# Gated recurrence, relative-position attention, tanh recurrence and top-two expert feed-forward

A Trainium2 kernel in raw Bass, and a series of changes to it. Each change is traced through the code, then its result is given.

Three blocks run in turn: a gated recurrence over 128 steps that also makes the relative scores, attention with the output transposes, and a block that joins a second tanh recurrence to routing and the expert layers. In the last block `chunks` walks eight chunks of `TC = 16` steps. The tensor and scalar engines alternate on the recurrence through `s_r` and `s_h2`, while the previous chunk is routed: the tensor engine forms logits, state rows and positions in PSUM banks, the vector engine chooses experts and slots, and the pool engine scatters rows to `xg_dram`. `over_tiles` then carries 71 tiles of 128 rows through the expert layers, and SP loads the tiles, adds padding and writes the combined output. Hand-written semaphores order the engines, counting finished steps, chunks, links or tiles, or DMA completions in sixteens.

## The inputs

The reference program's inputs, by name, type and shape:

~~~text
x: float32 [32, 128, 128]
cond_1024: float32 [32, 128]
L0_cond_W: float32 [128, 256]
L0_cond_b: float32 [128]
L0_cond_alpha: float32 [128]
L0_attn_Wq: float32 [128, 128]
L0_attn_bq: float32 [128]
L0_attn_Wk: float32 [128, 128]
L0_attn_bk: float32 [128]
L0_attn_Wv: float32 [128, 128]
L0_attn_bv: float32 [128]
L0_attn_Wo: float32 [128, 128]
L0_attn_bo: float32 [128]
L0_attn_rel_k_emb: float32 [257, 8]
L0_attn_rel_v_emb: float32 [257, 8]
L0_cond2_Wx: float32 [128, 128]
L0_cond2_Wh: float32 [128, 128]
L0_cond2_b: float32 [128]
L0_ffn_router_w: float32 [8, 128]
L0_ffn_expert_w1: float32 [8, 512, 128]
L0_ffn_expert_b1: float32 [8, 512]
L0_ffn_expert_w2: float32 [8, 128, 512]
L0_ffn_expert_b2: float32 [8, 128]
~~~

## The kernel

This version passes the check below. Parts that the changes do not touch are left out, as marked.

~~~python
from contextlib import ExitStack
import concourse.bass as bass
from concourse import mybir
F32 = mybir.dt.float32
U32 = mybir.dt.uint32
I32 = mybir.dt.int32
ALU = mybir.AluOpType
ACT = mybir.ActivationFunctionType
AX = mybir.AxisListType
P = 128
B = 32
T = 128
D = 128
H = 16
DH = D // H
QUAD = 4
NHG = H // QUAD
BANK = 512
E = 8
FF = 512
FC = FF // P
TC = BANK // B
NCH = T // TC
JT = BANK // P
GB = 4
NG = B // GB
N = B * T
NT = N // P
CAP = N + P
NS = 71
NULL = NS - 2 * N // P
MT = NT + 1
REL = 2 * T - 1
LOWEST = -3.0e38
def build(nc, a):
    with ExitStack() as ctx:
        def sb(name, shape, dt=F32):
            return ctx.enter_context(nc.sbuf_tensor(name, shape, dt))
        def sem(name):
            return ctx.enter_context(nc.semaphore(name))
        s2_dram = nc.dram_tensor("s2_scratch", (H * B, T, T), F32).ap()
# ... lines 42 to 54 left out
        OT = q_all[:].rearrange("p b t -> p (b t)").rearrange("p (t b) -> p t b", b=B)
        xT = k_all[:].rearrange("p b t -> p (b t)").rearrange("p (t b) -> p t b", b=B)
        TOT = hs[:].rearrange("p t b -> p (t b)").rearrange("p (b h d) -> p b h d", h=H, d=DH)
        att = ctx.enter_context(ExitStack())
        def sba(name, shape, dt=F32):
            return att.enter_context(nc.sbuf_tensor(name, shape, dt))
        KB = [sba(f"KB{i}", [P, QUAD, QUAD, T]) for i in range(2)]
        HH = H // 2
        RING = 4
# ... lines 64 to 67 left out
        def sbs(name, shape, dt=F32):
            return scan.enter_context(nc.sbuf_tensor(name, shape, dt))
# ... lines 70 to 75 left out
        RK = sbs("RK", [P, REL])
        QD = [sbs(f"QD{i}", [P, QUAD, QUAD, B]) for i in range(3)]
        SETS = 4
        stage = [sbs(f"s2stage{i}", [P, NHG, QUAD, T]) for i in range(SETS)]
        banks = ctx.enter_context(nc.psum_tensor("banks", [P, 8 * BANK], F32))
# ... lines 81 to 109 left out
        VG = B // 4
        parts = ((0, 1), (1, 3), (3, 4))
        PARTS = len(parts)
        NQ = T // QUAD
        LATE = 9
        def state(t):
            return hs[:, t, :] if t >= 0 else h0[:]
        def relk_window(j, t):
            return RK[32 * j:32 * j + 32, T - 1 - t:2 * T - 1 - t]
# ... lines 119 to 126 left out
        def values(pe, g, bank):
            for j in range(4):
                mm = pe.matmul(ps[bank][:, j * D:(j + 1) * D], hs[:, :, 4 * g + j], wv[:], start=True, stop=True)
            mm.then_inc(s_vps, 1)
        def copy_values(dve, g, bank):
            dve.wait_ge(s_vps, g + 1)
# ... lines 133 to 135 left out
        def quad(G):
            return slice(QUAD * G, QUAD * G + QUAD)
        with nc.Block() as block:
            @block.sync
            def _(sp):
                for dst, src in ((wz[:], a["wz"]), (wh[:], a["wh"]), (h0[:], a["condT"]), (cols[:], a["cols"])):
                    sp.dma_start(dst, src).then_inc(s_scan_in, 16)
                sp.dma_start(xT1[:, 0:TC, :], a["xT"][:, 0:TC, :]).then_inc(s_x[0], 16)
                sp.dma_start(xz[0][:], a["xz"][:, 0:TC]).then_inc(s_xz[0], 16)
                sp.dma_start(RK[:], a["rk"]).then_inc(s_att_in, 16)
                for dst, src in ((mask[:], a["mask"]), (wq[:], a["wq"]), (wk[:], a["wk"])):
                    sp.dma_start(dst, src).then_inc(s_att_in, 16)
                sp.dma_start(xT1[:, TC:, :], a["xT"][:, TC:, :]).then_inc(s_x[1], 16)
                sp.dma_start(xz[1][:], a["xz"][:, TC:2 * TC]).then_inc(s_xz[1], 16)
                win = bass.AP(a["relv"].tensor, 0, [[DH, P], [1, T * DH]])
                sp.dma_start(relv[:].rearrange("p q d -> p (q d)"), win).then_inc(s_late, 16)
                for dst, src in ((wv[:], a["wv"]), (wo[:], a["wo"]), (wx2[:], a["wx2"]), (wh2[:], a["wh2"]),
                                 (wod[:], a["wod"]), (hc[:], a["condT"]), (ident[:], a["ident"]), (bv_bc[:], a["bv"].partition_broadcast(P))):
                    sp.dma_start(dst, src).then_inc(s_late, 16)
                for G in range(NQ):
                    m = (G + 1) // QUAD
                    if (G + 1) % QUAD == 0 and 1 <= m < NCH - 1:
                        sp.wait_ge(s_pre, m * TC)
                        sp.dma_start(xz[(m + 1) % 2][:], a["xz"][:, (m + 1) * TC:(m + 2) * TC])\
                          .then_inc(s_xz[(m + 1) % 2], 16)
                    if G < NQ - 2:
                        sp.wait_ge(s_s2c, PARTS * (G + 1))
                    else:
                        sp.wait_ge(s_s2e, 2 * (G - NQ + 3))
                    sp.dma_start(s2_out[:, :, quad(G), :], stage[G % SETS][:]).then_inc(s_s2w[G % SETS], 16)
                for s in range(SETS):
                    sp.wait_ge(s_s2w[s], 16 * (NQ // SETS))
                for U in range(RING // 2):
                    load_relative(sp, U)
                sp.wait_ge(s_late, 16 * LATE)
            @block.tensor
            def _(pe):
                pe.wait_ge(s_scan_in, 16 * 4)
                def column_products(bank, lo, hi, w, moving, first, last):
                    for c in range(QUAD):
                        at = slice(32 * c, 32 * c + 32)
                        mm = pe.matmul(ps[bank][at, lo:hi], w[:, at], moving, start=first, stop=last,
                                       tile_position=(0, 32 * c), skip_group_check=True)
                    return mm
# ... lines 180 to 195 left out
                def scores(t):
# ... lines 197 to 208 left out
                    if tl == QUAD - 1:
                        mm.then_inc(s_s2, 1)
                input_sums(0)
                for t in range(T):
                    SG, k = t // QUAD, t % QUAD
                    G = SG - 2
                    if t:
                        pe.wait_ge(s_h, t)
                    column_products(SG % 2, k * B, (k + 1) * B, wh, state(t - 1), False, True).then_inc(s_gpre, 1)
                    if k == 0 and SG >= 1:
                        query_sums(SG - 1)
# ... lines 220 to 245 left out
            def _(act):
                act.preload_act_table_set("sigmoid_and_others")
                act.wait_ge(s_scan_in, 16 * 4)
                act.wait_ge(s_leak, 1)
                act.activation(gl[:, :, 1], h0[:], ACT.Copy, scale=leak[:, 0:1])
                def copy_keys(G):
                    act.wait_ge(s_kps, G + 1)
                    act.activation(k_all[:, :, quad(G)].rearrange("p b t -> p t b"),
                                   ps[3][:, 0:QUAD * B].rearrange("p (t b) -> p t b", b=B), ACT.Identity,
                                   bias=cols[:, 3:4]).then_inc(s_kf, 1)
                for t in range(T):
                    SG, k = t // QUAD, t % QUAD
                    act.wait_ge(s_gpre, t + 1)
                    act.activation(gl[:, :, 0], ps[SG % 2][:, k * B:(k + 1) * B], ACT.Sigmoid, bias=cols[:, 0:1])\
                       .then_inc(s_gate, 1)
                    act.wait_ge(s_pre, t + 1)
                    act.activation(hs[:, t, :], pre[:, :, 1], ACT.Tanh).then_inc(s_h, 1)
                    if t + 1 < T:
                        act.wait_ge(s_h, t + 1)
                        act.activation(gl[:, :, 1], hs[:, t, :], ACT.Copy, scale=leak[:, 0:1])
                    if k == 0 and SG >= 2:
                        copy_keys(SG - 2)
                def copy_last(G):
                    act.wait_ge(s_s2, G + 1)
                    act.wait_ge(s_s2w[G % SETS], 16 * (G // SETS))
                    for j in (2, 3):
                        op = act.activation(stage[G % SETS][:, j].rearrange("p q k -> p (q k)"), ps[4 + j][:], ACT.Copy)
                    op.then_inc(s_s2e, 1)
                copy_keys(NQ - 2)
                copy_last(NQ - 2)
                copy_keys(NQ - 1)
                copy_last(NQ - 1)
                act.wait_ge(s_kf, NQ)
                act.wait_ge(s_kz, 2)
                load_keys(act, 0)
                act.preload_act_table_set("exp_and_others")
                load_keys(act, 1)
            @block.vector
            def _(dve):
# ... lines 285 to 299 left out
                for t in range(T):
                    SG, k = t // QUAD, t % QUAD
                    G = SG - 2
                    if t % TC == 0:
                        dve.wait_ge(s_xz[t // TC % 2], 16 * (t // TC // 2 + 1))
                    dve.wait_ge(s_gate, t + 1)
                    dve.tensor_tensor_scan(pre[:].rearrange("p b x -> p (b x)"),
# ... lines 307 to 336 left out
            def _(pool):
                pool.memset(V9[:, :, :, DH:], 1.0)
                for i in range(2):
                    pool.memset(KB[i][:], 0.0).then_inc(s_kz, 1)
                pool.wait_ge(s_att_in, 16 * 4)
                def block_queries(G):
                    pool.wait_ge(s_qf, G + 1)
                    if G >= 3:
                        pool.wait_ge(s_s2, G - 2)
                    for h in range(QUAD if G < NQ - 1 else 2):
                        t = QUAD * (G + 1) + 1 + h // 2
                        if h % 2 == 0 and t < T:
                            pool.wait_ge(s_pre, t + 1)
                        op = pool.tensor_scalar(QD[G % 3][:, :, h, :], q_all[:, :, quad(G)].rearrange("p b t -> p t b"),
                                                mask[:, h:h + 1], None, ALU.mult)
                    op.then_inc(s_qd, 1)
                for G in range(NQ):
                    block_queries(G)
        scan.close()
        def column_products(pe, bank, lo, hi, w, moving, first=True, last=True):
            for c in range(QUAD):
                at = slice(32 * c, 32 * c + 32)
                mm = pe.matmul(ps[bank][at, lo:hi], w[:, at], moving, start=first, stop=last,
                               tile_position=(0, 32 * c), skip_group_check=True)
            return mm
# ... lines 362 to 364 left out
        with ExitStack() as st4:
            def sb4(name, shape, dt=F32):
                return st4.enter_context(nc.sbuf_tensor(name, shape, dt))
            UG = 2 * GB
            NU = NG * UG
            LEAD = 3
            PAIRS = B // 2
            QL = 32
            QJ = T // QL
            JOBS = 4
            JOB_AT = (1, 2, 3, 4)
            PIECE_AT = (5, 6, 8, 9)
            LAST_PIECE_AT = (5, 6, 7, 7)
            QPJ = QL // JOBS
            GBH = GB * H
            PT = [sb4(f"PT{i}", [P, GBH // 2, T // 2 + 1, 2, 2]) for i in range(2)]
# ... lines 381 to 414 left out
            def bank6_jobs(S):
                return max(0, (S - 1) // 2) + relative_jobs(S, 1)
            def w1_copied(b):
                return bank6_jobs(2 * b + 2) + 1
# ... lines 419 to 421 left out
            with nc.Block() as block:
                @block.sync
                def _(sp):
                    for U in range(RING // 2, NU):
                        if U >= RING:
                            sp.wait_ge(s_add, U - RING + 1)
                        load_relative(sp, U)
                        if U % UG == UG // 2 and 0 < U // UG < NG - 1:
                            sp.wait_ge(s_s1, UG * (U // UG))
                            load_keys(sp, U // UG + 1)
                    for i in range(2):
                        sp.wait_ge(s_kb[i], NG // 2 * 16 * QUAD)
                    sp.dma_start(xT[:], a["xT"]).then_inc(s_xb, 16)
                    sp.wait_ge(s_xb, 16)
# ... lines 436 to 477 left out
                def _(pe):
                    def content_scores(b):
# ... lines 480 to 484 left out
                        for j in range(QUAD):
# ... lines 486 to 488 left out
                            if j % 2:
                                mm.then_inc(s_s1, 1)
                    def turn_scores(U):
                        pe.wait_ge(s_sub, U + 1)
                        for x in range(2):
# ... lines 494 to 496 left out
                            for j in range(4):
                                mm = pe.transpose(blocked[:, j // 2, j % 2], sc[U % RING][:, 4 * x + j, :], ident[:])
                            mm.then_inc(s_tr, 1)
                    def value_product(b):
                        S = 2 * b + 2
# ... lines 502 to 508 left out
                        for h in range(H):
                            i, j = h // QJ, h % QJ
                            bh = b % GB * H + h
                            mm = pe.matmul(ps[6][32 * j:32 * j + DH + 1, i * T:(i + 1) * T], V9[:, b, h, :],
                                           PT[b // GB % 2][:, bh // 2, 0:T // 2, bh % 2, :], start=True, stop=True,
                                           tile_position=(0, 32 * j))
                        mm.then_inc(s_w1, 1)
                    def relative_product(g, k, bank):
                        for ql in range(k * QPJ, (k + 1) * QPJ):
                            for j in range(QJ):
                                q = QL * j + ql
                                mm = pe.matmul(ps[bank][32 * j:32 * j + DH, ql % QPJ * GBH:(ql % QPJ + 1) * GBH],
                                               relv[:, T - 1 - q, :], PT[g % 2][:, :, q // 2, :, q % 2],
                                               start=True, stop=True, tile_position=(0, 32 * j))
                        mm.then_inc(s_w2, 1)
                    def turn_values(b):
                        pe.wait_ge(s_e6, w1_copied(b))
# ... lines 526 to 530 left out
                        for i in range(4):
                            mm = pe.transpose(ps[7][:, i * T:(i + 1) * T], w1e[:, i * T:(i + 1) * T], ident[:])
                        mm.then_inc(s_w1t, 1)
                    content_scores(0)
                    values(pe, VG // 2, 7)
# ... lines 536 to 565 left out
                    for c in range(NG):
                        if c >= 4:
                            pe.wait_ge(s_otd if c % 2 else s_ot, c // 2 - 1)
                        turned = ps[4 + c % 4][:].rearrange("p (t b) -> p b t", b=GB)
                        for j in range(GB):
                            mm = pe.transpose(turned[:, j], TOT[:, GB * c + j].rearrange("p h d -> p (h d)"), ident[:])
                        mm.then_inc(s_tt, 1)
                    pe.wait_ge(s_otd, NG // 2)
                    pe.wait_ge(s_ot, NG // 2)
                    inputs_of_scan2(pe, 0, wf, OT, 0, TC, False).then_inc(s_in, 1)
                @block.vector
                def _(dve):
# ... lines 578 to 631 left out
                def _(act):
                    def numerators(U):
                        g, u = U // UG, U % UG
                        pairs = PT[g % 2][:, :, 0:T // 2].rearrange("p a q h x -> p a (q h x)")
                        if u == 0 and g >= 2:
                            act.wait_ge(s_w2, JOBS * (g - 1))
                        for x in range(2):
                            act.wait_ge(s_tr, 2 * U + x + 1)
                            act.activation(pairs[:, 2 * (2 * u + x):2 * (2 * u + x) + 2],
                                           ps[4 + x][:].rearrange("p (a r) -> p a r", a=2), ACT.Exp,
                                           scale=DH ** -0.5).then_inc(s_exp, 1)
                    def copy_relative(g, k, bank, done):
                        act.wait_ge(s_w2, JOBS * g + k + 1)
                        if k == 0 and g >= 1:
                            act.wait_ge(s_w2t, GB * g)
                        act.activation(w2e[:, :, k * QPJ:(k + 1) * QPJ],
                                       ps[bank][:].rearrange("p (q n) -> p n q", n=GBH), ACT.Copy).then_inc(done, 1)
                    for S in range(NU + 1):
                        g, s = S // UG, S % UG
                        if S < NU:
                            numerators(S)
                        if S >= 2 and S % 2 == 0:
                            b = (S - 2) // 2
                            act.wait_ge(s_w1, b + 1)
                            if b:
                                act.wait_ge(s_w1t, b)
                            act.activation(w1e[:], ps[6][:], ACT.Copy).then_inc(s_e6, 1)
                        if 1 <= g < NG and s in JOB_AT:
                            copy_relative(g - 1, JOB_AT.index(s), 6 if s % 2 else 7, s_e6 if s % 2 else s_e7)
                    for k in range(JOBS):
                        copy_relative(NG - 1, k, k, s_e2)
                    for c in range(0, NG, 2):
                        act.wait_ge(s_tt, c + 1)
                        act.activation(OT[:, :, GB * c:GB * (c + 1)], ps[4 + c % 4][:].rearrange("p (t b) -> p t b", b=GB),
                                       ACT.Copy).then_inc(s_ot, 1)
        att.close()
        SEG = NCH * E
        x1r = sb("x1r", [P, NT, D])
        xg_dram = nc.dram_tensor("expert_inputs", (E * CAP + NULL * P, D + 1), F32).ap()
        yg_dram = nc.dram_tensor("expert_outputs", (2 * N + (E + NULL) * P, D), F32).ap()
# ... lines 672 to 726 left out
        s_v = sem("routing_chain")
        s_ea = sem("router_shift_ready")
        s_eb = sem("router_exp_ready")
        s_sel = sem("choices_ready")
        s_pos = sem("positions_ready")
        s_slot = sem("rows_and_slots_ready")
        s_sc = [sem(f"rows_scattered{i}") for i in range(2)]
        s_slotf = sem("slot_numbers_ready")
        s_init = sem("routing_start_values_set")
        s_tab = sem("tile_table_ready")
        s_end = sem("expert_ends_ready")
        s_val = sem("tile_values_ready")
        s_row = sem("tile_values_in_rows")
        s_fill = sem("padding_scattered")
        WEIGHTS_IN = 2 * 16 * E
        VLINKS = 20
        RX = 8
        CA = 4
        NA = 3 * RX
        NB = NS - NA
        ALINKS = 7
        TLINKS = 16
        SPREAD = 2 * RX
        assert NA <= (2 * CA * BANK - E * (P - 1)) // P and NB >= 2 * N // P + E - 1 - NA
        def tiles_until(c):
            return 2 * (max(c, CA - 1) + 1) * BANK // P + E - 1
        def before(m, j):
            return h2[m % 2][:, j - 1, :] if j else h2[1 - m % 2][:, TC - 1, :] if m else hc[:]
        def chunks(step):
            for m in range(NCH + 1):
                step(m, m < NCH, m >= 1)
        xr = [sb(f"xr{i}", [P, D + 1]) for i in range(RX)]
        yr = [sb(f"yr{i}", [P, D]) for i in range(RX)]
        xt = [sb(f"xt{i}", [P, P]) for i in range(2)]
        w1b = [sb(f"w1b{i}", [P, FF + FC]) for i in range(2)]
        w2b = [sb(f"w2b{i}", [P, FC * D + D]) for i in range(2)]
        hid = [sb(f"hid{i}", [P, FC, P]) for i in range(2)]
        s_xr = [sem(f"tile_rows_loaded{i}") for i in range(RX)]
        s_ys = [sem(f"tile_outputs_scattered{i}") for i in range(RX)]
        s_tx = sem("tile_transposed")
        s_xt = sem("tile_columns_ready")
        s_w1 = sem("first_weights_ready")
        s_up = sem("hidden_sums_ready")
        s_hid = sem("hidden_ready")
        s_dn = sem("output_sums_ready")
        s_yr = sem("tile_outputs_ready")
        s_w2r = sem("second_weights_ready")
        s_tpass = sem("gpsimd_tile_wait_passed")
        def over_tiles(eng, step, late=None):
            for i in range(SPREAD // RX):
                for k in range(RX):
                    step(i, k, i * RX + k, True, True)
            if late:
                late()
            with eng.Fori(SPREAD // RX, NS // RX) as i:
                for k in range(RX):
                    step(i, k, i * RX + k, True, True)
            for k in range(RX - 1):
                i = NS // RX
                step(i, k, i * RX + k, k < RX - 2, k < RX - 3)
        RY = 4
        yb = [sb(f"yb{i}", [P, 2, JT, D]) for i in range(RY)]
        s_yb = [sem(f"expert_outputs_loaded{i}") for i in range(RY)]
        s_o0 = sem("first_choice_added")
        s_sum = sem("chunk_summed")
        s_out = sem("output_written")
        COMBINE = 44
        def loaded_behind(c):
            return max(tiles_until(c) - 1 + RX, COMBINE + 2 + 2 * c)
        def stored_behind(c):
            return COMBINE + JT * (c + 1) + RX - 2
        assert all(COMBINE + JT * c >= loaded_behind(c) - RX + 6 for c in range(NCH - 1))
        def fill(eng, e):
            end = eng.value_load(ends[0:1, e:e + 1], min_val=0, max_val=E * CAP - P)
            eng.dma_start(xg_dram[bass.ds(end, P), :], pad[:, e, :]).then_inc(s_fill, 16)
        with nc.Block() as block:
            @block.sync
            def _(sp):
                sp.dma_start(packed[:], a["packed"]).then_inc(s_rin, 16)
                sp.dma_start(x1r[:], a["xrow"]).then_inc(s_xrow, 16)
                sp.wait_ge(s_pad, 1)
                sp.dma_start(xg_dram[E * CAP:, :].rearrange("(n p) w -> p n w", p=P), pad[:, E:, :]).then_inc(s_null, 16)
                sp.wait_ge(s_null, 16)
                for e in range(E):
                    sp.wait_ge(s_h2, (e // 2 + 1) * TC + 1)
                    sp.dma_start(w1a[:, e], a["w1b1"][:, e]).then_inc(s_win, 16)
                    sp.dma_start(w2all[:, e], a["w2b2"][:, e]).then_inc(s_win, 16)
                sp.wait_ge(s_win, WEIGHTS_IN)
                sp.wait_ge(s_tab, ALINKS)
                for o in range(2):
                    sp.wait_ge(s_sc[o], CA // 2 * 16 * 2 * JT)
                def load(t):
                    i, k = t // RX, t % RX
                    first = sp.value_load(tab[0:1, 1, t:t + 1], min_val=0, max_val=E * CAP + (NULL - 1) * P)
                    if i:
                        sp.wait_ge(s_ys[k], i * 16)
                    sp.dma_start(xr[k][:], xg_dram[bass.ds(first, P), :]).then_inc(s_xr[k], 16)
                yin = yg_dram[0:2 * N, :].rearrange("(x c p j) d -> c x p j d", x=2, j=JT, p=P)
                rows_out = a["out"].rearrange("(c p j) d -> c p j d", j=JT, p=P)
                def load_outputs(c):
                    if c >= RY:
                        sp.wait_ge(s_sum, c - RY + 1)
                    for x in range(2):
                        sp.dma_start(yb[c % RY][:, x], yin[c, x]).then_inc(s_yb[c % RY], 16)
                def store(c, sums, lo=0, hi=JT):
                    sp.wait_ge(s_sum, sums)
                    sp.dma_start(rows_out[c][:, lo:hi], x1r[:, c * JT + lo:c * JT + hi, :]).then_inc(s_out, 16)
                for t in range(NS):
                    if t == NA:
                        sp.wait_ge(s_fill, 16 * E)
                        for o in range(2):
                            sp.wait_ge(s_sc[o], NCH // 2 * 16 * 2 * JT)
                        sp.wait_ge(s_tab, TLINKS)
                    load(t)
                    if t == SPREAD:
                        sp.wait_ge(s_end, 1)
                    if SPREAD <= t < SPREAD + E:
                        fill(sp, t - SPREAD)
                    for c in range(NCH - 1):
                        if t == loaded_behind(c):
                            load_outputs(c)
                        if t == stored_behind(c):
                            store(c, c + 1)
                for c in range(NCH - 1):
                    if stored_behind(c) >= NS and COMBINE + JT * (c + 1) < NS:
                        store(c, c + 1)
                for k in range(RX):
                    sp.wait_ge(s_ys[k], 16 * (NS // RX + (k < NS % RX)))
                load_outputs(NCH - 1)
                for c in range(NCH - 1):
                    if COMBINE + JT * (c + 1) >= NS:
                        store(c, c + 1)
                store(NCH - 1, NCH, 0, JT // 2)
                store(NCH - 1, NCH + 1, JT // 2, JT)
                sp.wait_ge(s_out, 16 * (NCH + 1))
            @block.tensor
            def _(pe):
                def step(m, scan_on, route_on):
                    r, o = m % 2, 1 - m % 2
                    if not scan_on:
                        pe.wait_ge(s_h2, T + 1)
                    if m == 1:
                        pe.wait_ge(s_rin, 16)
                        pe.wait_ge(s_init, 1)
                    for j in range(TC):
                        if scan_on:
                            t = m * TC + j
                            pe.wait_ge(s_h2, t + 1)
                            column_products(pe, r, j * B, (j + 1) * B, wh2, before(m, j), False, True).then_inc(s_r, 1)
                            if 6 <= j < 10 and m + 1 < NCH:
                                inputs_of_scan2(pe, m + 1, wx2, xT, 4 * (j - 6), 4, True)
                            if 11 <= j < 15 and m + 1 < NCH:
                                inputs_of_scan2(pe, m + 1, wf, OT, 4 * (j - 11), 4, False)
                            if j in (0, 1, 10, 15):
                                k = (0, 1, 10, 15).index(j)
                                if k == 0 and m >= 2:
                                    pe.wait_ge(s_x1r, m - 1)
                                outputs = OT[:, m * TC + 4 * k:m * TC + 4 * k + 4, :].rearrange("p t b -> p (t b)")
                                mm = column_products(pe, 6 - m % 2, k * P, (k + 1) * P, outputs, wo[:])
                                if k == JT - 1:
                                    mm.then_inc(s_y, 1)
                        if not route_on:
                            continue
                        c = m - 1
                        at_lg, at_rt = (2, 3) if scan_on else (7, 6)
                        def logits(k):
                            mm = column_products(pe, at_lg, k * E, (k + 1) * E, tile(k), rwT[:])
                            if k == JT - 1:
                                mm.then_inc(s_lg, 1)
                        def rows_of(k):
                            mm = column_products(pe, at_rt, k * P, (k + 1) * P, tile(k), ident[:])
                            if k == JT - 1:
                                mm.then_inc(s_rt, 1)
                        def tile(k):
                            return h2[o][:].rearrange("p t b -> p (t b)")[:, k * P:(k + 1) * P]
                        if j == 2:
                            pe.wait_ge(s_slot, c + 1)
                        if 2 <= j < 2 + JT:
                            if scan_on:
                                logits(j - 2)
                                rows_of(j - 2)
                            elif j == 2:
                                for k in range(JT):
                                    logits(k)
                                for k in range(JT):
                                    rows_of(k)
                        if j == 10 and scan_on:
                            positions(c, 4, 0)
                        if j == 13 and scan_on and c == CA + 1:
                            table_rows(0)
                def positions(c, bank, lo):
                    pe.wait_ge(s_sel, c + 1)
                    chosen = both[:].rearrange("p j e -> p (j e)")
                    column_products(pe, bank, lo, lo + JT * E, upper, chosen)
                    column_products(pe, bank, lo + JT * E, lo + 2 * JT * E, ones, chosen).then_inc(s_pos, 1)
                def table_rows(n):
                    pe.wait_ge(s_val, n + 1)
                    pe.matmul(ps[7][0:32, P:3 * P], ones[:, 0:32], spread[:].rearrange("p v s -> p (v s)"), start=True,
                              stop=True, tile_position=(0, 0), skip_group_check=True).then_inc(s_row, 1)
                chunks(step)
                pe.sem_inc(s_up, 2)
                pe.sem_inc(s_dn, 2)
                def turn(i, k, s):
                    pe.wait_ge(s_xr[k % RX], i * 16 + 16)
                    pe.wait_ge(s_xt, s + 1)
                    pe.transpose(ps[k % 2][:, 0:P], xr[k % RX][:, 0:D], ident[:]).then_inc(s_tx, 1)
                def up(k, s):
                    pe.wait_ge(s_xt, s + 3)
                    pe.wait_ge(s_w1, s + 1)
                    pe.wait_ge(s_hid, s + 1)
                    for f in range(FC):
                        mm = pe.matmul(ps[2 + k % 2][:, f * P:(f + 1) * P], w1b[k % 2][:, f * P:(f + 1) * P], xt[k % 2][:],
                                       start=True, stop=True)
                    mm.then_inc(s_up, 1)
                turn(0, 0, 0)
                turn(0, 1, 1)
                up(0, 0)
                def step(i, k, s, has_next, has_second):
                    if has_second:
                        turn(i + (k + 2) // RX, k + 2, s + 2)
                    if has_next:
                        up(k + 1, s + 1)
                    if isinstance(s, int) and s == 4:
                        positions(NCH - 1, 7, JT * E)
                    if isinstance(s, int) and s == 12:
                        table_rows(1)
                    pe.wait_ge(s_hid, s + 3)
                    pe.wait_ge(s_w2r, s + 1)
                    pe.wait_ge(s_yr, s + 1)
                    for f in range(FC):
                        mm = pe.matmul(ps[4 + k % 2][:, 0:D], hid[k % 2][:, f, :], w2b[k % 2][:, f * D:(f + 1) * D],
                                       start=(f == 0), stop=(f == FC - 1))
                    mm.then_inc(s_dn, 1)
                over_tiles(pe, step)
            @block.scalar
            def _(act):
                act.sem_inc(s_h2, 1)
                def step(m, scan_on, route_on):
                    r = m % 2
                    for j in range(TC):
                        if scan_on:
                            t = m * TC + j
                            act.wait_ge(s_r, t + 1)
                            act.activation(h2[r][:, j, :], ps[r][:, j * B:(j + 1) * B], ACT.Tanh,
                                           bias=bias2[:]).then_inc(s_h2, 1)
                        if route_on and scan_on and j == 9:
                            act.wait_ge(s_ea, m)
                            act.activation(ex[:], lg[:], ACT.Exp).then_inc(s_eb, 1)
                chunks(step)
                act.preload_act_table_set("gelu_and_others")
                act.wait_ge(s_tab, ALINKS)
                act.wait_ge(s_win, WEIGHTS_IN)
                act.sem_inc(s_hid, 2)
                def gelu(k, s):
                    act.wait_ge(s_up, s + 3)
                    act.wait_ge(s_dn, s + 1)
                    for f in range(FC):
                        op = act.activation(hid[k % 2][:, f, :], ps[2 + k % 2][:, f * P:(f + 1) * P], ACT.Gelu,
                                            bias=w1b[k % 2][:, FF + f:FF + f + 1])
                    op.then_inc(s_hid, 1)
                def weights(k, s):
                    e = act.value_load(tab[0:1, 0, bass.ds(s, 1)], min_val=0, max_val=E - 1)
                    act.wait_ge(s_hid, s + 1)
                    act.wait_ge(s_up, s + 1)
                    act.activation(w1b[k % 2][:].unsqueeze(1), w1a[:, bass.ds(e, 1), :], ACT.Copy).then_inc(s_w1, 1)
                weights(0, 0)
                weights(1, 1)
                gelu(0, 0)
                def step(i, k, s, has_next, has_second):
                    if has_second:
                        weights(k, s + 2)
                    if has_next:
                        gelu(k + 1, s + 1)
                def late():
                    act.wait_ge(s_tab, TLINKS)
                over_tiles(act, step, late)
                act.preload_act_table_set("exp_and_others")
                act.wait_ge(s_ea, NCH)
                act.activation(ex[:], lg[:], ACT.Exp).then_inc(s_eb, 1)
            @block.gpsimd
            def _(pool):
                pool.wait_ge(s_rin, 16)
                pool.memset(ones[:], 1.0)
                pool.memset(pad[:, :, 0:D], 0.0)
                pool.tensor_copy(pad[:, :, D].bitcast(U32), padid[:]).then_inc(s_pad, 1)
                def step(m, scan_on, route_on):
                    if not route_on:
                        return
                    if not scan_on:
                        return
                    c, o = m - 1, 1 - m % 2
                    pool.wait_ge(s_slot, c + 2)
                    for k in range(2 * JT):
                        pool.indirect_dma_start(xg_dram, bass.IndirectOffsetOnAxis(slotu[o][:, k:k + 1], 0),
                                                rows[o][:, k, :], None).then_inc(s_sc[o], 16)
                chunks(step)
                def step(i, k, s, has_next, has_second):
                    pool.wait_ge(s_yr, s + 3)
                    pool.sem_inc(s_tpass, 1)
                    pool.indirect_dma_start(yg_dram, bass.IndirectOffsetOnAxis(xr[k][:, D:].bitcast(U32), 0),
                                            yr[k][:], None).then_inc(s_ys[k], 16)
                    if isinstance(s, int) and RX <= s < RX + 2 * JT:
                        if s == RX:
                            pool.wait_ge(s_slot, NCH + 1)
                        pool.indirect_dma_start(xg_dram, bass.IndirectOffsetOnAxis(slotu[1][:, k:k + 1], 0),
                                                rows[1][:, k, :], None).then_inc(s_sc[1], 16)
                over_tiles(pool, step)
            @block.vector
            def _(dve):
                dve.sem_inc(s_slot, 1)
                dve.wait_ge(s_rin, 16)
                dve.wait_ge(s_pad, 1)
                for i, at in enumerate((E, SEG)):
                    dve.memset(jumps[i][:, :, at:], 0.0)
                dve.tensor_copy(offs[:, 0, :], ebase[:]).then_inc(s_init, 1)
                dve.wait_ge(s_init, 1)
                def add_rows(m):
                    at = x1r[:, m * JT:(m + 1) * JT, :]
                    dve.tensor_tensor(at, at, bo_bc[:].unsqueeze(1).broadcast_to([P, JT, D]), ALU.add).then_inc(s_bo, 1)
                    dve.wait_ge(s_y, m + 1)
                    dve.wait_ge(s_bo, m + 1)
                    dve.tensor_tensor(at, ps[6 - m % 2][:].rearrange("p (j d) -> p j d", d=D), at, ALU.add).then_inc(s_x1r, 1)
                n = [0]
                def tlink(op):
                    n[0] += 1
                    op.then_inc(s_tab, 1)
                    dve.wait_ge(s_tab, n[0])
                def count(out, lo, op, link):
                    link(dve.tensor_tensor(gt[:, :, lo:], offs[:, 0, :].unsqueeze(2).broadcast_to([P, E, MT - lo]),
                                           marks[:, :, lo:], op))
                    link(dve.tensor_reduce(out, gt[:, :, lo:], AX.X, ALU.add))
                def tile_values(i):
                    tlink(dve.tensor_reduce(value[:], jumps[i][:], AX.X, ALU.add))
                    dve.tensor_tensor(spread[:], ident[:].unsqueeze(1).broadcast_to([P, 2, P]),
                                      value[:].unsqueeze(2).broadcast_to([P, 2, P]), ALU.mult).then_inc(s_val, 1)
                def tile_table(i, lo, hi):
# ... lines 1063 to 1065 left out
                def early_table(part):
                    if part == 0:
                        count(full[:], 1, ALU.is_ge, tlink)
                        for i, at in enumerate((E, SEG)):
                            dve.tensor_copy(jumps[i][:, 1, at:at + 1], turns[:, 1:2])
                    if part == 1:
                        dve.tensor_scalar(leaps[:], full[:], float(-P), float(CAP), ALU.mult, ALU.add)
                        tlink(dve.tensor_tensor_scan(filled[:], ones[:, 0:E], full[:], 0.0, ALU.mult, ALU.add))
                        dve.tensor_scalar(cut[:], filled[:], float(NA), None, ALU.min)
                        dve.scalar_tensor_tensor(out=jumps[0][:, 0, 0:E], in0=filled[:], scalar=turns[:, 0:1],
                                                 in1=ones[:, 0:E], op0=ALU.is_le, op1=ALU.mult)
# ... lines 1077 to 1079 left out
                        tlink(dve.tensor_tensor(begun[:, 0, 1:E], cut[:, 1:E], cut[:, 0:E - 1], ALU.subtract))
                        dve.tensor_scalar(jumps[1][:, 1, SEG + 1:], begun[:, 0, 0:1], float(P), None, ALU.mult)
                        tile_values(0)
                    if part == 2:
# ... lines 1084 to 1116 left out
                def choose(c, bank, part):
                    if part == 0:
                        dve.wait_ge(s_lg, c + 1)
                        link(c, dve.tensor_copy(lgc[:], ps[bank][:, 0:JT * E].rearrange("p (j e) -> p j e", e=E)))
                        dve.tensor_reduce(small[:, 0, :], lgc[:], AX.X, ALU.max)
                        for j in range(JT):
                            op = dve.max(top[:, j, :], lgc[:, j, :])
                        link(c, op)
                        dve.tensor_tensor(lg[:], lgc[:], over_e(small[:, 0, :]), ALU.subtract).then_inc(s_ea, 1)
                    if part == 1:
                        for j in range(JT):
# ... lines 1128 to 1136 left out
                def state_rows(c, bank, part):
                    to = rows[c % 2]
                    if part == 0:
                        dve.wait_ge(s_rt, c + 1)
                        if c >= 2:
                            dve.wait_ge(s_sc[c % 2], c // 2 * 16 * 2 * JT)
                    dve.tensor_copy(to[:, part * JT:(part + 1) * JT, 0:D], ps[bank][:].rearrange("p (j d) -> p j d", d=D))
                    if part == 1:
                        link(c, dve.tensor_copy(to[:, :, D].bitcast(U32), destf[:]))
                        link(c, dve.tensor_scalar(destf[:], destf[:], float(BANK), None, ALU.add))
                def slots(c, bank, lo, part):
# ... lines 1148 to 1157 left out
                    if part == 2:
                        dve.tensor_reduce(slotf[:], exs[:], AX.X, ALU.add).then_inc(s_slotf, 1)
                        dve.wait_ge(s_slotf, c + 1)
                        dve.tensor_copy(slotu[c % 2][:], slotf[:].rearrange("p x j -> p (x j)")).then_inc(s_slot, 1)
                def weights(c):
                    dve.wait_ge(s_eb, c + 1)
# ... lines 1164 to 1172 left out
                    if c == NCH - 1:
                        link(c, op)
                def step(m, scan_on, route_on):
                    if not route_on:
                        return
                    if not scan_on:
                        return
                    c = m - 1
                    k[0] = 0
                    for part in range(3):
                        choose(c, 2, part)
                    for part in range(2):
                        state_rows(c, 3, part)
                    for part in range(3):
                        slots(c, 4, 0, part)
                    weights(c)
                    count(begun[:, c + 1, :], 0, ALU.is_gt, lambda op: link(c, op))
                    assert k[0] == VLINKS, k
                    if CA - 1 <= c < CA + 2:
                        early_table(c - CA + 1)
                    if m == 1:
                        dve.wait_ge(s_xrow, 16)
                        add_rows(0)
                    add_rows(m)
                    dve.wait_ge(s_slot, c + 2)
# ... lines 1198 to 1270 left out
def kernel(x, cond_1024, L0_cond_W, L0_cond_b, L0_cond_alpha, L0_attn_Wq, L0_attn_bq, L0_attn_Wk, L0_attn_bk,
# ... lines 1272 to 1280 left out
    def rows(v):
        return np.tile(np.asarray(v, np.float32)[None, :], (P, 1))
    last_e, not_end = np.arange(NCH * E) % E == E - 1, np.arange(NCH * E) < NCH * E - 1
    arrays = {
# ... lines 1285 to 1296 left out
        "mask": np.tile(np.eye(QUAD, dtype=np.float32), (P // QUAD, 1)),
# ... lines 1298 to 1315 left out
    a = {n: nc.dram_tensor(f"in_{n}", v.shape, mybir.dt.from_np(v.dtype), kind="ExternalInput").ap()
         for n, v in arrays.items()}
    a["out"] = nc.dram_tensor("out_rows", (T * B, D), F32, kind="ExternalOutput").ap()
# ... lines 1319 to 1323 left out
~~~

## The check

Each version is built for the chip and then run in the instruction-level simulator with its race detector on. The run must end, and the outputs must be finite and agree with the reference within bounds. A version can fail by a data race (a PSUM bank conflict among them), a semaphore race, a deadlock, NaN or inf, wrong values, a read of memory that it has not written, or a refusal by the build. The simulator fills memory that was never written with NaN and refuses most reads of bytes that still belong to an earlier tile.

## Change 1, to the kernel above

~~~diff
--- before.py
+++ after.py
@@ -885,35 +885,38 @@
                                 mm = column_products(pe, 6 - m % 2, k * P, (k + 1) * P, outputs, wo[:])
                                 if k == JT - 1:
                                     mm.then_inc(s_y, 1)
+                        if scan_on and j in (5, 9, 13):
+                            if j == 5 and 1 <= m < NCH - 1:
+                                pe.wait_ge(s_ea, m)
+                            logits(m, (j - 5) // JT)
                         if not route_on:
                             continue
                         c = m - 1
-                        at_lg, at_rt = (2, 3) if scan_on else (7, 6)
-                        def logits(k):
-                            mm = column_products(pe, at_lg, k * E, (k + 1) * E, tile(k), rwT[:])
-                            if k == JT - 1:
-                                mm.then_inc(s_lg, 1)
+                        at_rt = 3 if scan_on else 6
                         def rows_of(k):
-                            mm = column_products(pe, at_rt, k * P, (k + 1) * P, tile(k), ident[:])
+                            mm = column_products(pe, at_rt, k * P, (k + 1) * P, states(o, k), ident[:])
                             if k == JT - 1:
                                 mm.then_inc(s_rt, 1)
-                        def tile(k):
-                            return h2[o][:].rearrange("p t b -> p (t b)")[:, k * P:(k + 1) * P]
+                        if j == 1:
+                            logits(c, JT - 1)
                         if j == 2:
                             pe.wait_ge(s_slot, c + 1)
                         if 2 <= j < 2 + JT:
                             if scan_on:
-                                logits(j - 2)
                                 rows_of(j - 2)
                             elif j == 2:
                                 for k in range(JT):
-                                    logits(k)
-                                for k in range(JT):
                                     rows_of(k)
-                        if j == 10 and scan_on:
+                        if j == 6 and scan_on:
                             positions(c, 4, 0)
                         if j == 13 and scan_on and c == CA + 1:
                             table_rows(0)
+                def states(r, k):
+                    return h2[r][:].rearrange("p t b -> p (t b)")[:, k * P:(k + 1) * P]
+                def logits(c, k):
+                    mm = column_products(pe, 2 if c < NCH - 1 else 7, k * E, (k + 1) * E, states(c % 2, k), rwT[:])
+                    if k == JT - 1:
+                        mm.then_inc(s_lg, 1)
                 def positions(c, bank, lo):
                     pe.wait_ge(s_sel, c + 1)
                     chosen = both[:].rearrange("p j e -> p (j e)")
@@ -969,7 +972,7 @@
                             act.wait_ge(s_r, t + 1)
                             act.activation(h2[r][:, j, :], ps[r][:, j * B:(j + 1) * B], ACT.Tanh,
                                            bias=bias2[:]).then_inc(s_h2, 1)
-                        if route_on and scan_on and j == 9:
+                        if route_on and scan_on and j == 5:
                             act.wait_ge(s_ea, m)
                             act.activation(ex[:], lg[:], ACT.Exp).then_inc(s_eb, 1)
                 chunks(step)
~~~

The change moves the router's `logits` products for three of a chunk's four state groups to scan steps 5, 9 and 13 of that chunk, and issues `positions` and the scalar engine's `Exp` earlier. Two things are to be checked: whether `rwT` has landed before the first `logits` of chunk 0 reads it, and whether every read of `table_rows(0)` results in `ps[7]` precedes `logits(NCH - 1, 0)`.

`sp.dma_start(packed[:], a["packed"]).then_inc(s_rin, 16)` brings `rwT`, and the tensor engine's `pe.wait_ge(s_rin, 16)` stands under `if m == 1:`. The new block runs whenever `scan_on and j in (5, 9, 13)`, so it also runs at `m = 0`. There `1 <= m < NCH - 1` is false, and `logits(0, 0)` is issued at step 5. Until then the tensor engine has waited in this block only on `s_h2`, which the scalar engine raises once at its start and then after waiting on `s_r`, a count of the tensor engine's own products. The product into `ps[2]` reads `packed` with nothing ordering it behind the DMA, which is a data race.

`table_rows(0)` is issued at `c == CA + 1`, so at `m = 6`, step 13. `logits(7, 0)` writes `ps[7]` at `m = 7`, step 5, behind `s_x1r >= 6` and `s_slot >= 7`. Those show `add_rows(5)` and `slots(5)`, while the vector engine calls `early_table(2)` after `slots(5)`. Its reads are unordered too, a second fault, but chunk 0 comes before chunk 7 and its race is met first.

Verdict: it fails with a data race.

Result: the version failed with a data race.

~~~text
RaceCondition: Single-core race (core 0)
READ(packed) without proper synchronization with prior op WRITE(packed) that updates router_inputs_loaded to 16, but this READ only waited on router_inputs_loaded >= 0. The prior op is SDMA packets on HWDGE queue of SP (qSPDynamicHW) engines 0,1,2,3,4,5,6,7,8,9,10,11,12,13,14,15 (#148 on engine 0).
Prior Instruction I-8278 :  SP DMACopy out=[dt.float32@packed_set:[[697, 128], [1, 697]]] in=[dt.float32@in_packed_set:[[697, 128], [1, 697]]] queue=qSPDynamicHW mode=Copy oob_is_err=True cce_op=AluOpType.bypass single_packet=False ant_dge_precooked=True  update:S[router_inputs_loaded]+=16
[cut]
~~~

## Change 2, to the kernel above

~~~diff
--- before.py
+++ after.py
@@ -969,7 +969,7 @@
                             act.wait_ge(s_r, t + 1)
                             act.activation(h2[r][:, j, :], ps[r][:, j * B:(j + 1) * B], ACT.Tanh,
                                            bias=bias2[:]).then_inc(s_h2, 1)
-                        if route_on and scan_on and j == 9:
+                        if route_on and scan_on and j == 5:
                             act.wait_ge(s_ea, m)
                             act.activation(ex[:], lg[:], ACT.Exp).then_inc(s_eb, 1)
                 chunks(step)
~~~

The change issues the scalar engine's `Exp` of `lg` after scan step 5 of a chunk instead of after step 9. Two things are to be checked: whether `s_ea` can reach `m` without any scalar-engine work queued behind that wait, and whether `weights` has read the previous chunk's `ex` before this `Exp` overwrites it.

`s_ea` reaches `m` in `choose` for chunk `m - 1`, behind `dve.wait_ge(s_lg, c + 1)`. The tensor engine raises `s_lg` to `m` with `logits(3)` at `j == 5` of chunk `m`. Its wait there, `s_h2 >= t + 1`, counts the opening `act.sem_inc(s_h2, 1)` and the `Tanh` of every step up to 4 of this chunk. The moved `Exp` stands behind the `Tanh` of step 5, so that count is already supplied. The other waits on the path look further back: `s_slot >= m` needs `slots(m - 2)`, `add_rows(m - 1)` needs the products of step 15 of chunk `m - 1`, and `weights(m - 2)` needs the `Exp` of chunk `m - 1`. No scalar work behind the wait is needed.

`weights(m - 2)` is issued in vector step `m - 1` and `choose` for chunk `m - 1` in vector step `m`, on one strict FIFO queue. The subtraction that raises `s_ea` to `m` therefore follows every read of `ex` by `weights(m - 2)`. The `Exp` waits for that count, so it overwrites only values already used.

Verdict: it passes the check.

Result: the version passed the check.

## Change 3, to the kernel above

~~~diff
--- before.py
+++ after.py
@@ -866,7 +866,6 @@
                     if not scan_on:
                         pe.wait_ge(s_h2, T + 1)
                     if m == 1:
-                        pe.wait_ge(s_rin, 16)
                         pe.wait_ge(s_init, 1)
                     for j in range(TC):
                         if scan_on:
~~~

The change removes the tensor engine's own wait on `s_rin` at chunk 1 and leaves the wait on `s_init`. Two things are to be checked: whether the increment of `s_init` comes only after a wait that shows the `packed` load complete, and whether every tensor-engine read of data that this load brings comes after the `s_init` wait.

The vector engine raises `s_slot` once, passes `dve.wait_ge(s_rin, 16)`, then waits on `s_pad`, clears parts of `jumps`, and only then issues `dve.tensor_copy(offs[:, 0, :], ebase[:]).then_inc(s_init, 1)`. The `packed` load is the one printed DMA on `s_rin`, and it adds 16. The Trainium skill, page "DMA: Bandwidth & Descriptors", states that the full 16 means all data has landed. `s_init` at 1 therefore implies a complete `packed`, and the tensor engine's `pe.wait_ge(s_init, 1)` inherits that order.

Tensor work of chunk 0 uses `wh2`, `wo`, `wx2` and `hc`, which the first block loads under `s_late` and waits for with `16 * LATE`. It also uses `xT`, loaded under `s_xb` in the second block, and `wf` and `OT`, which that block's last products already read. The calls to `logits`, `rows_of`, `positions` and `table_rows` all stand below `if not route_on: continue` or after `chunks(step)`, so the earliest runs at `m = 1`, step 2. The `s_init` wait stands ahead of the step loop at `m == 1`, so every such read follows it.

Verdict: it passes the check.

Result: the version passed the check.

## Change 4, to the kernel above

This one passes the check and is taken as given; a later change starts from it.

~~~diff
--- before.py
+++ after.py
@@ -914,6 +914,12 @@
                             positions(c, 4, 0)
                         if j == 13 and scan_on and c == CA + 1:
                             table_rows(0)
+                def states(r, k):
+                    return h2[r][:].rearrange("p t b -> p (t b)")[:, k * P:(k + 1) * P]
+                def logits(c, k):
+                    mm = column_products(pe, 2 if c < NCH - 1 else 7, k * E, (k + 1) * E, states(c % 2, k), rwT[:])
+                    if k == JT - 1:
+                        mm.then_inc(s_lg, 1)
                 def positions(c, bank, lo):
                     pe.wait_ge(s_sel, c + 1)
                     chosen = both[:].rearrange("p j e -> p (j e)")
~~~

## Change 5, on top of change 4

~~~diff
--- before.py
+++ after.py
@@ -866,7 +866,6 @@
                     if not scan_on:
                         pe.wait_ge(s_h2, T + 1)
                     if m == 1:
-                        pe.wait_ge(s_rin, 16)
                         pe.wait_ge(s_init, 1)
                     for j in range(TC):
                         if scan_on:
@@ -885,32 +884,33 @@
                                 mm = column_products(pe, 6 - m % 2, k * P, (k + 1) * P, outputs, wo[:])
                                 if k == JT - 1:
                                     mm.then_inc(s_y, 1)
+                        if scan_on and j in (5, 9, 13):
+                            if j == 5 and m == 0:
+                                pe.wait_ge(s_rin, 16)
+                            if j == 5 and 1 <= m < NCH - 1:
+                                pe.wait_ge(s_ea, m)
+                            if j == 5 and m == NCH - 1:
+                                pe.wait_ge(s_tab, ALINKS)
+                            logits(m, (j - 5) // JT)
                         if not route_on:
                             continue
                         c = m - 1
-                        at_lg, at_rt = (2, 3) if scan_on else (7, 6)
-                        def logits(k):
-                            mm = column_products(pe, at_lg, k * E, (k + 1) * E, tile(k), rwT[:])
-                            if k == JT - 1:
-                                mm.then_inc(s_lg, 1)
+                        at_rt = 3 if scan_on else 6
                         def rows_of(k):
-                            mm = column_products(pe, at_rt, k * P, (k + 1) * P, tile(k), ident[:])
+                            mm = column_products(pe, at_rt, k * P, (k + 1) * P, states(o, k), ident[:])
                             if k == JT - 1:
                                 mm.then_inc(s_rt, 1)
-                        def tile(k):
-                            return h2[o][:].rearrange("p t b -> p (t b)")[:, k * P:(k + 1) * P]
+                        if j == 1:
+                            logits(c, JT - 1)
                         if j == 2:
                             pe.wait_ge(s_slot, c + 1)
                         if 2 <= j < 2 + JT:
                             if scan_on:
-                                logits(j - 2)
                                 rows_of(j - 2)
                             elif j == 2:
                                 for k in range(JT):
-                                    logits(k)
-                                for k in range(JT):
                                     rows_of(k)
-                        if j == 10 and scan_on:
+                        if j == 6 and scan_on:
                             positions(c, 4, 0)
                         if j == 13 and scan_on and c == CA + 1:
                             table_rows(0)
@@ -975,7 +975,7 @@
                             act.wait_ge(s_r, t + 1)
                             act.activation(h2[r][:, j, :], ps[r][:, j * B:(j + 1) * B], ACT.Tanh,
                                            bias=bias2[:]).then_inc(s_h2, 1)
-                        if route_on and scan_on and j == 9:
+                        if route_on and scan_on and j == 5:
                             act.wait_ge(s_ea, m)
                             act.activation(ex[:], lg[:], ACT.Exp).then_inc(s_eb, 1)
                 chunks(step)
~~~

The change moves most `logits` products into the chunk that makes their states, issues `positions` and `Exp` earlier, and places waits on `s_rin`, `s_ea` and `s_tab` before those products. Two things are to be checked: whether `s_ea` at `m` shows bank 2 copied to `lgc` before `logits(m, 0)` overwrites it, and whether `s_tab` reaches `ALINKS` without tensor work queued behind that wait.

In `choose` part 0 the copy of `ps[bank][:, 0:JT * E]` to `lgc` comes first, and the subtraction that raises `s_ea` reads `lgc`. Chunks pass in order, one increment each, so `s_ea >= m` shows that chunk `m - 1` has left bank 2. `logits(m, 0)` waits for it at step 5 for `m` from 1 to 6; chunk 0 has no predecessor and chunk 7 uses bank 7. That `choose` needs `s_lg >= m`, raised by `logits(m - 1, 3)` at step 1, ahead of the wait.

`s_tab` is counted by `tlink` on the vector engine, and SP reads the early `tab` entries only behind `ALINKS`. `early_table` runs for `c` = 3, 4 and 5, in vector steps 4 to 6. The last tensor work feeding `early_table` in these steps is `positions(5, 4, 0)` at `m = 6`, step 6, and `table_rows(0)` at `m = 6`, step 13. Both precede `m = 7`, step 5, and the `Exp` that `weights(5)` waits for stands in scalar chunk 6. The count is reached with nothing behind the wait, and, since the early `tab` entries are taken from those rows, bank 7 is free when `logits(7, 0)` writes it.

Verdict: it passes the check.

Result: the version passed the check.

## Change 6, on top of change 5

~~~diff
--- before.py
+++ after.py
@@ -889,8 +889,6 @@
                                 pe.wait_ge(s_rin, 16)
                             if j == 5 and 1 <= m < NCH - 1:
                                 pe.wait_ge(s_ea, m)
-                            if j == 5 and m == NCH - 1:
-                                pe.wait_ge(s_tab, ALINKS)
                             logits(m, (j - 5) // JT)
                         if not route_on:
                             continue
~~~

The change removes the tensor engine's wait for `s_tab` to reach `ALINKS` before the last chunk's first `logits` product. Two things are to be checked: whether a remaining wait orders the vector engine's reads of `table_rows(0)` results in `ps[7]` before `logits(NCH - 1, 0)` writes that bank, and whether those products leave columns `P:3 * P` of the bank intact.

`table_rows(0)` writes `ps[7][0:32, P:3 * P]` at `m = 6`, step 13, and the vector engine takes the result in `early_table(2)`, called with `c = 5` in vector step 6. Ahead of `logits(7, 0)` at `m = 7`, step 5, waits on three semaphores remain. `s_x1r >= 6` shows `add_rows(0)` to `add_rows(5)`, the last of them in vector step 5. `s_slot >= 7` is the opening 1 plus `slots(0)` to `slots(5)`, and vector step 6 calls `slots(5)` before `weights(5)`, `count` and `early_table(2)`. `s_h2` shows the `Tanh` of step 4, while the scalar wait for `s_ea` at 7 follows the `Tanh` of step 5. None covers the vector engine's read.

The `logits` products of chunk 7 write columns 0 to 31, so columns 128 to 383 keep their data. `column_products` nevertheless writes partitions 0 to 31, where the table rows lie. The Trainium skill, page "PSUM — Partial Sum Buffer", states that two engines on one bank and quadrant at once collide whatever the columns. The vector read and the tensor write are an unordered pair on bank 7.

Verdict: it fails with a data race.

Result: the version failed with a data race.

~~~text
PsumBankConflict: PSUM bank conflict (core 0): PE WRITE(banks) and the earlier DVE READ(banks) both use PSUM bank 7, partitions 0-31, and nothing orders them: the earlier instruction is DVE instruction #1642 and engine PE is only synchronized with DVE instructions through #1632. Two engines may not access one 2048-byte PSUM bank within the same 32-partition quadrant at the same time, reads included and whether or not their bytes overlap (here partitions 0-31 on DVE and 0-31 on PE): the bank is one single-ported RAM per partition and the hardware does not arbitrate. On trn2 the NEFF runs to completion and NRT reports TRAINIUM_NC_ERROR_TYPE_PSUM_COLLISION (NRT_EXEC_COMPLETED_WITH_ERR, code 1004), a colliding read can return corrupted data and a colliding Activation or DVE write is mostly dropped; measured for every pairing of a PE write, an Activation read or write and a DVE read or write in one block, clean across quadrants and across banks. Order the two with a semaphore wait, or put them on different banks. (neuron-cc's scheduler fences such pairs, in a pass concourse does not run; Tile serializes the accesses to each PSUM bank.)
[cut]
~~~

## Change 7, on top of change 5

~~~diff
--- before.py
+++ after.py
@@ -772,13 +772,14 @@
         s_yr = sem("tile_outputs_ready")
         s_w2r = sem("second_weights_ready")
         s_tpass = sem("gpsimd_tile_wait_passed")
+        UNROLLED = SPREAD + RX
         def over_tiles(eng, step, late=None):
-            for i in range(SPREAD // RX):
+            for i in range(UNROLLED // RX):
+                if late and i == SPREAD // RX:
+                    late()
                 for k in range(RX):
                     step(i, k, i * RX + k, True, True)
-            if late:
-                late()
-            with eng.Fori(SPREAD // RX, NS // RX) as i:
+            with eng.Fori(UNROLLED // RX, NS // RX) as i:
                 for k in range(RX):
                     step(i, k, i * RX + k, True, True)
             for k in range(RX - 1):
@@ -799,6 +800,12 @@
         def fill(eng, e):
             end = eng.value_load(ends[0:1, e:e + 1], min_val=0, max_val=E * CAP - P)
             eng.dma_start(xg_dram[bass.ds(end, P), :], pad[:, e, :]).then_inc(s_fill, 16)
+        def scatter_step(c, k):
+            return (c + 1) * TC + 10 + 2 * k
+        behind_scan = [(NCH - 2, k) for k in range(2 * JT) if scatter_step(NCH - 2, k) >= T]
+        scatter_tiles = dict(enumerate(behind_scan))
+        scatter_tiles.update((RX + k + k // 2, (NCH - 1, k)) for k in range(2 * JT))
+        assert len(behind_scan) < RX and scatter_step(NCH - 3, 2 * JT - 1) < T
         with nc.Block() as block:
             @block.sync
             def _(sp):
@@ -884,14 +891,6 @@
                                 mm = column_products(pe, 6 - m % 2, k * P, (k + 1) * P, outputs, wo[:])
                                 if k == JT - 1:
                                     mm.then_inc(s_y, 1)
-                        if scan_on and j in (5, 9, 13):
-                            if j == 5 and m == 0:
-                                pe.wait_ge(s_rin, 16)
-                            if j == 5 and 1 <= m < NCH - 1:
-                                pe.wait_ge(s_ea, m)
-                            if j == 5 and m == NCH - 1:
-                                pe.wait_ge(s_tab, ALINKS)
-                            logits(m, (j - 5) // JT)
                         if not route_on:
                             continue
                         c = m - 1
@@ -910,7 +909,7 @@
                             elif j == 2:
                                 for k in range(JT):
                                     rows_of(k)
-                        if j == 6 and scan_on:
+                        if j == 7 and scan_on:
                             positions(c, 4, 0)
                         if j == 13 and scan_on and c == CA + 1:
                             table_rows(0)
@@ -1020,22 +1019,27 @@
                         return
                     if not scan_on:
                         return
-                    c, o = m - 1, 1 - m % 2
+                    c = m - 1
                     pool.wait_ge(s_slot, c + 2)
                     for k in range(2 * JT):
-                        pool.indirect_dma_start(xg_dram, bass.IndirectOffsetOnAxis(slotu[o][:, k:k + 1], 0),
-                                                rows[o][:, k, :], None).then_inc(s_sc[o], 16)
+                        if scatter_step(c, k) < T:
+                            pool.wait_ge(s_h2, scatter_step(c, k) + 1)
+                            scatter(c, k)
+                def scatter(c, k):
+                    o = c % 2
+                    pool.indirect_dma_start(xg_dram, bass.IndirectOffsetOnAxis(slotu[o][:, k:k + 1], 0),
+                                            rows[o][:, k, :], None).then_inc(s_sc[o], 16)
                 chunks(step)
                 def step(i, k, s, has_next, has_second):
                     pool.wait_ge(s_yr, s + 3)
                     pool.sem_inc(s_tpass, 1)
                     pool.indirect_dma_start(yg_dram, bass.IndirectOffsetOnAxis(xr[k][:, D:].bitcast(U32), 0),
                                             yr[k][:], None).then_inc(s_ys[k], 16)
-                    if isinstance(s, int) and RX <= s < RX + 2 * JT:
-                        if s == RX:
+                    if isinstance(s, int) and s in scatter_tiles:
+                        c, n = scatter_tiles[s]
+                        if (c, n) == (NCH - 1, 0):
                             pool.wait_ge(s_slot, NCH + 1)
-                        pool.indirect_dma_start(xg_dram, bass.IndirectOffsetOnAxis(slotu[1][:, k:k + 1], 0),
-                                                rows[1][:, k, :], None).then_inc(s_sc[1], 16)
+                        scatter(c, n)
                 over_tiles(pool, step)
             @block.vector
             def _(dve):
~~~

The change spreads the pool engine's row scatters over scan steps and tiles, unrolls eight more tiles, moves `positions` to step 7, and deletes the `logits` block at steps 5, 9 and 13. Two things are to be checked: whether all `JT` column groups of `logits` are written before `s_lg` counts the chunk, and whether every scatter that `s_sc` must count is issued.

`choose` part 0 waits for `s_lg >= c + 1` and copies `ps[bank][:, 0:JT * E]`, 32 columns, eight for each of four state groups. With the block at steps 5, 9 and 13 deleted, the one remaining call is `logits(c, JT - 1)` at `j == 1`. It writes columns 24 to 31 and, since `k == JT - 1`, raises `s_lg`. No `logits` product writes columns 0 to 23 for any chunk. `start=True` does not blank them: the Trainium skill, page "PSUM — Partial Sum Buffer", states that the first matmul of a group clears bits, not data. The vector engine takes old bank contents as logits for three groups in four, so maximum, choices and weights are wrong for those rows.

`scatter_step(6, k)` is `122 + 2 * k`, so `k` = 0 to 2 go in the scan and 3 to 7 at tiles 0 to 4. Chunk 7 takes tiles 8, 9, 11, 12, 14, 15, 17 and 18. `UNROLLED` is 24, so all these `s` are integers and each `s_sc` reaches 512. The scatters are complete, yet they carry rows to experts chosen from stale numbers.

Verdict: it gives wrong values.

Result: the version gave wrong values.

~~~text
output 0 (32, 128, 128): relative error 2.576e-01 (under 2e-2 is asked for); farthest at (14, 84, 56): 0.4593905806541443 for -1.2641032934188843
~~~

## Change 8, on top of change 5

~~~diff
--- before.py
+++ after.py
@@ -975,7 +975,7 @@
                             act.wait_ge(s_r, t + 1)
                             act.activation(h2[r][:, j, :], ps[r][:, j * B:(j + 1) * B], ACT.Tanh,
                                            bias=bias2[:]).then_inc(s_h2, 1)
-                        if route_on and scan_on and j == 5:
+                        if route_on and scan_on and j == 9:
                             act.wait_ge(s_ea, m)
                             act.activation(ex[:], lg[:], ACT.Exp).then_inc(s_eb, 1)
                 chunks(step)
~~~

The change issues the scalar engine's `Exp` of `lg` after scan step 9 instead of step 5, with `positions` remaining at step 6. Two things are to be checked: whether `s_sel` can reach the count that `positions` waits for without the `s_eb` increment of that `Exp`, and whether `lg` keeps the chunk's values until the `Exp` has read them.

The wait on `s_eb` is the first line of `weights(c)`, and the vector `step` calls it after `choose`, `state_rows` and `slots`. `slots(c, 4, 0, part)` takes the bank and column that `positions(c, 4, 0)` fills, so the choices behind `s_sel` are made ahead of `weights(c)`. `choose` itself starts on `s_lg >= m`, raised at step 1 by `logits(m - 1, 3)`. The tensor engine therefore passes the `s_sel` wait at step 6 while the scalar engine may have run no further than the `Tanh` of step 6. It goes on to raise `s_r` for steps 7, 8 and 9, the scalar engine reaches the `Exp`, and `s_ea` at `m` has been raised in `choose` part 0.

`lg` is written by the subtraction in `choose` part 0 of chunk `m - 1`. The same line next writes it for chunk `m`, one vector step later. Between the two stands `weights(m - 1)` with `dve.wait_ge(s_eb, m)`, and the `Exp` raises `s_eb` to `m` when it completes. The later issue lengthens that wait but cannot let the rewrite pass the read.

Verdict: it passes the check.

Result: the version passed the check.

## Change 9, on top of change 5

~~~diff
--- before.py
+++ after.py
@@ -799,6 +799,12 @@
         def fill(eng, e):
             end = eng.value_load(ends[0:1, e:e + 1], min_val=0, max_val=E * CAP - P)
             eng.dma_start(xg_dram[bass.ds(end, P), :], pad[:, e, :]).then_inc(s_fill, 16)
+        def scatter_step(c, k):
+            return (c + 1) * TC + 10 + 2 * k
+        behind_scan = [(NCH - 2, k) for k in range(2 * JT) if scatter_step(NCH - 2, k) >= T]
+        scatter_tiles = dict(enumerate(behind_scan))
+        scatter_tiles.update((RX + k + k // 2, (NCH - 1, k)) for k in range(2 * JT))
+        assert len(behind_scan) < RX and scatter_step(NCH - 3, 2 * JT - 1) < T
         with nc.Block() as block:
             @block.sync
             def _(sp):
@@ -910,7 +916,7 @@
                             elif j == 2:
                                 for k in range(JT):
                                     rows_of(k)
-                        if j == 6 and scan_on:
+                        if j == 7 and scan_on:
                             positions(c, 4, 0)
                         if j == 13 and scan_on and c == CA + 1:
                             table_rows(0)
@@ -1020,22 +1026,27 @@
                         return
                     if not scan_on:
                         return
-                    c, o = m - 1, 1 - m % 2
+                    c = m - 1
                     pool.wait_ge(s_slot, c + 2)
                     for k in range(2 * JT):
-                        pool.indirect_dma_start(xg_dram, bass.IndirectOffsetOnAxis(slotu[o][:, k:k + 1], 0),
-                                                rows[o][:, k, :], None).then_inc(s_sc[o], 16)
+                        if scatter_step(c, k) < T:
+                            pool.wait_ge(s_h2, scatter_step(c, k) + 1)
+                            scatter(c, k)
+                def scatter(c, k):
+                    o = c % 2
+                    pool.indirect_dma_start(xg_dram, bass.IndirectOffsetOnAxis(slotu[o][:, k:k + 1], 0),
+                                            rows[o][:, k, :], None).then_inc(s_sc[o], 16)
                 chunks(step)
                 def step(i, k, s, has_next, has_second):
                     pool.wait_ge(s_yr, s + 3)
                     pool.sem_inc(s_tpass, 1)
                     pool.indirect_dma_start(yg_dram, bass.IndirectOffsetOnAxis(xr[k][:, D:].bitcast(U32), 0),
                                             yr[k][:], None).then_inc(s_ys[k], 16)
-                    if isinstance(s, int) and RX <= s < RX + 2 * JT:
-                        if s == RX:
+                    if isinstance(s, int) and s in scatter_tiles:
+                        c, n = scatter_tiles[s]
+                        if (c, n) == (NCH - 1, 0):
                             pool.wait_ge(s_slot, NCH + 1)
-                        pool.indirect_dma_start(xg_dram, bass.IndirectOffsetOnAxis(slotu[1][:, k:k + 1], 0),
-                                                rows[1][:, k, :], None).then_inc(s_sc[1], 16)
+                        scatter(c, n)
                 over_tiles(pool, step)
             @block.vector
             def _(dve):
~~~

The change spaces the pool engine's row scatters over scan steps, assigns the remaining ones to tiles through `scatter_tiles`, and moves `positions` to step 7. Two things are to be checked: whether each chunk's scatters have read `rows` and `slotu` before the vector engine rewrites them, and whether `over_tiles` passes every key of `scatter_tiles` to the pool's `step` as an integer `s`.

`state_rows(c)` rewrites `rows[c % 2]` behind `dve.wait_ge(s_sc[c % 2], c // 2 * 16 * 2 * JT)`, the full count of every earlier chunk of that parity, and `slots` rewrites `slotu` later on the same queue. The last scatter of chunk `c - 2` is issued at scan step `16 * c + 8`, before chunk `c + 1` of the scan needs the rewrite. This place holds.

Chunk 7 gets keys 8, 9, 11, 12, 14, 15, 17 and 18. `over_tiles` passes integers for `range(SPREAD // RX)`, `s` from 0 to 15, and for the tail, 64 to 70; between them `eng.Fori` supplies a register, and `isinstance(s, int)` is false. Keys 17 and 18 never match, so scatters 6 and 7 of chunk 7 are not issued.

`s_sc[1]` ends at 30 * 16 = 480. At `t == NA`, 24, SP waits for 512 ahead of `load(24)`. `turn` of that row block needs `s_xr[0] >= 64` and has 48, so `up` stops, `gelu` waits on `s_up`, and the pool waits on `s_yr`. No remaining instruction raises `s_sc[1]`: deadlock.

Verdict: it deadlocks.

Result: the version deadlocked.

~~~text
DeadlockException: Deadlock detected!
simulate(): machine quiescent with 5 timeline(s) still parked — deadlock:
  The program has branches, so an instruction said to be still to come may never run.
  Core 0: SP is stuck at I-8779 (EventSemaphore, just before kernel.py:826): rows_scattered1 (Sem179) is 480 and must be >= 512. Everything found on this core that adds to it has run; PL I-12868 (DMACopy, kernel.py:1037) is the last in program order.
  Core 0: PL is stuck at I-12921 (EventSemaphore, just before kernel.py:1043): tile_outputs_ready (Sem209) is 24 and must be >= 25. DVE I-14144 (TensorTensor, kernel.py:1280) would add 1, but comes 9 instructions after I-14121, where DVE is stuck; 48 more instructions would add to it.
[cut]
~~~
